# A change to a kernel

A Trainium2 kernel in raw Bass. Each change is traced through the code before it is run; then its result is given, and at the end why.

## The inputs

From the reference program:

~~~python
kernel_name = 'mk_lm_tower_d1_tok_ids1024_r4_bf1a18'
~~~

The reference program's inputs, by name, type and shape:

~~~text
x: int32 [4, 1024]
L0_tok_emb_table: float32 [50257, 256]
L0_attn_norm1_w: float32 [256]
L0_attn_norm1_b: float32 [256]
L0_attn_wq: float32 [256, 256]
L0_attn_bq: float32 [256]
L0_attn_wk: float32 [256, 256]
L0_attn_bk: float32 [256]
L0_attn_wv: float32 [256, 256]
L0_attn_bv: float32 [256]
L0_attn_wg: float32 [256, 256]
L0_attn_bg: float32 [256]
L0_attn_wo: float32 [256, 256]
L0_attn_bo: float32 [256]
L0_attn_gn_w: float32 [256]
L0_attn_gn_b: float32 [256]
L0_attn_norm2_w: float32 [256]
L0_attn_norm2_b: float32 [256]
L0_attn_w_in: float32 [256, 1364]
L0_attn_b_in: float32 [1364]
L0_attn_w_out: float32 [682, 256]
L0_attn_b_out: float32 [256]
L0_ffn_gate_w: float32 [256, 32]
L0_ffn_gate_b: float32 [32]
L0_ffn_w1: float32 [32, 256, 1024]
L0_ffn_b1: float32 [32, 1024]
L0_ffn_w2: float32 [32, 1024, 256]
L0_ffn_b2: float32 [32, 256]
~~~

## The kernel

This version passes the check below. Parts that the changes do not touch are left out, as marked.

~~~python
import concourse.bass as bass
from concourse import mybir
from contextlib import ExitStack
import numpy as np
f32 = mybir.dt.float32
f32r = mybir.dt.float32r
bf16 = mybir.dt.bfloat16
i32 = mybir.dt.int32
u32 = mybir.dt.uint32
ALU = mybir.AluOpType
ACT = mybir.ActivationFunctionType
AX = mybir.AxisListType
P = 128
B, S, D = 4, 1024, 256
T = B * S
KD = D // P
H, HD = 16, 16
J = 4
GT = J * P
G = T // GT
HID = 682
NH = -(-HID // P)
HW = [min(P, HID - n * P) for n in range(NH)]
E, F, C = 32, 1024, 308
MF = F // P
SP_ = 104
SJ = 3
CP = SP_ * SJ
ROW = D + 2
EPS = 1e-5
DUMP = CP
V_N1W, V_N1B, V_BQ, V_BK, V_BG, V_GNW, V_GNB, V_N2W, V_N2B = range(0, 18, 2)
V_BU = 18
V_BGL = V_BU + NH
V_ALL = V_BGL + NH
# ... lines 36 to 43 left out
K_TOK = K_IOTA + E
K_PAR = K_TOK + 8
K_ALL = K_PAR + 4
def shape_constants():
    c = np.zeros((P, K_ALL), np.float32)
    p = np.arange(P)
    pos = np.arange(S, dtype=np.float32)
    inv = np.power(np.float32(10000.0), (np.float32(-2.0) * np.arange(D // 2, dtype=np.float32) / np.float32(D))).astype(np.float32)
    ang = (pos[:, None] * inv[None, :]).astype(np.float32).astype(np.float64)
# ... lines 53 to 64 left out
    c[:, K_IOTA:K_TOK] = np.arange(E)[None, :]
# ... lines 66 to 68 left out
    empty[:, :, D] = (T + np.arange(CP, dtype=np.int32).reshape(SP_, SJ)).astype(np.int32).view(np.float32)
    return c, empty
def build(nc, idx, emb, consts, empty, vecs, rows, wq, wk, wv, wg, wo, w_in, w_out, gate_w, gate_b, w1, b1, w2, b2,
          out, xe):
    ctx = ExitStack()
    with ctx:
# ... lines 75 to 82 left out
        gb = sb("gb", [P, E])
        B1 = sb("B1", [P, E, MF])
        B2 = sb("B2", [P, E, KD])
# ... lines 86 to 90 left out
        Wout = sb("Wout", [P, NH, D])
        Gw = sb("Gw", [P, KD, E])
        strict = sb("strict", [P, P], bf16)
        ones = sb("ones", [P, P], bf16)
# ... lines 95 to 113 left out
        gateT = sb("gateT", [P, KD, GT])
# ... lines 115 to 122 left out
        gnT = sb("gnT", [P, KD, GT])
# ... lines 124 to 126 left out
        prodT = sb("prodT", [P, NH, GT])
        hf = sb("hf", [P, J, D])
        pl = sb("pl", [P, J, 2, ROW])
        emptyrow = pl[0:SP_, :, :, :].rearrange("p j k n -> p (j k n)")[:, 0:SJ * ROW]
        xtT = sb("xtT", [P, KD, GT])
        lgs = sb("lgs", [P, J, E])
        oh = sb("oh", [P, J * 2, E])
        ohc = sb("ohc", [P, J * 2, E])
        osum = sb("osum", [P, J, E], bf16)
        oacc = sb("oacc", [P, E], bf16)
        osg = sb("osg", [P, E])
        slot = sb("slot", [P, J * 2], i32)
# ... lines 139 to 141 left out
        idf = sb("idf", [P, J, 2])
# ... lines 143 to 147 left out
        st_h, st_2, st_3 = (tiny(24).rearrange("p (j n) -> p j n", j=J) for _ in range(3))
        mv_h, mv_2, mv_3 = (tiny(8).rearrange("p (j n) -> p j n", j=J) for _ in range(3))
        ve_h, r1, va_h, r2, ve_2, r_2, ve_3, r_3, dl, ed, den, wt1 = (tiny(J) for _ in range(12))
        gsum, gvar, grst = (tiny(64) for _ in range(3))
        pos, slf, over = (tiny(J * 2) for _ in range(3))
# ... lines 153 to 158 left out
        xeh, xel = (sb(n, [P, KD, CP], f32r) for n in ("xeh", "xel"))
        he = sb("he", [P, 2, CP])
        heh, hel = (sb(n, [P, MF, CP], f32r) for n in ("heh", "hel"))
        yT = sb("yT", [P, KD, CP])
        yw = sb("yw", [SP_, SJ, D])
        bank = [ctx.enter_context(nc.psum_tensor(f"bank{n}", [P, 512], f32)) for n in range(8)]
# ... lines 165 to 168 left out
        slots_empty = sem("slots_empty")
        first_idx_in, idx_in, emb_landed = sem("first_idx_in"), sem("idx_in"), sem("emb_landed")
# ... lines 171 to 183 left out
        gnT_full, gnT_taken, gg_set = sem("gnT_full"), sem("gnT_taken"), sem("gg_set")
        wo_full, wo_taken = sem("wo_full"), sem("wo_taken")
        stats_2, ve_2_set, r_2_set, x2n_set = (sem(n) for n in ("stats_2", "ve_2_set", "r_2_set", "x2n_set"))
        x2T_full, x2T_taken = sem("x2T_full"), sem("x2T_taken")
        u_full, u_taken, g_full, prod_set = sem("u_full"), sem("u_taken"), sem("g_full"), sem("prod_set")
        hx_add, hx_set = sem("hx_add"), sem("hx_set")
        o_full, hf_set, out_done = sem("o_full"), sem("hf_set"), sem("out_done")
        stats_3, ve_3_set, r_3_set, xt_set = (sem(n) for n in ("stats_3", "ve_3_set", "r_3_set", "xt_set"))
        xtT_full, xtT_taken = sem("xtT_full"), sem("xtT_taken")
        lg_full, lg_taken = sem("lg_full"), sem("lg_taken")
        top_set, dl_set, ed_set, oh_set, osum_set = (sem(n) for n in ("top_set", "dl_set", "ed_set", "oh_set", "osum_set"))
        route = sem("route")
        cnt_full, cnt_taken = sem("cnt_full"), sem("cnt_taken")
        oacc_set, slot_set, wt_set = sem("oacc_set"), sem("slot_set"), sem("wt_set")
        scattered = sem("scattered")
# ... lines 199 to 211 left out
        def wait(eng, s, n):
            if isinstance(n, int) and n <= 0:
                return
            eng.wait_ge(s, n)
        def wait_apart(eng, s, n):
            wait(eng, s, n)
            if not isinstance(n, int):
                eng.sem_inc(passed, 1)
        def own_columns(j, g, n):
            whole = vz[:, j, g * 256:g * 256 + 16]
            return bass.AP(whole.tensor, whole.offset, [list(whole.ap[0]), [256, n], [4 * HD + HD, 4], [1, HD]])
        def steps(eng, step):
            step(0, 0, True, False, True, 0)
            step(1, 1, True, True, True, 0)
            with eng.Fori(0, (G - 4) // 2) as i:
                for r in range(2):
                    step(i * 2 + (2 + r), r, True, True, True, i + 1)
            step(G - 2, 0, True, True, True, G // 2 - 1)
            step(G - 1, 1, True, True, False, G // 2 - 1)
            step(G, 0, False, True, False, G // 2)
        def experts(eng, part):
            part(0, 0, True, False, 1)
            part(1, 1, False, False, 1)
            with eng.Fori(0, (E - 4) // 2) as i:
                for r in range(2):
                    part(i * 2 + (2 + r), r, False, False, i + 2)
            part(E - 2, 0, False, False, E // 2)
            part(E - 1, 1, False, True, E // 2)
        @block.sync
        def _(sp):
            sp.dma_start(idxg[:, :], idx[0]).then_inc(first_idx_in, 16)
            sp.dma_start(const[:, :], consts).then_inc(in_small, 16)
            sp.dma_start(vec[:, :], vecs).then_inc(in_small, 16)
            sp.dma_start(row[:, :, :], rows.partition_broadcast(P)).then_inc(in_small, 16)
            sp.dma_start(gb[:, :], gate_b.partition_broadcast(P)).then_inc(in_small, 16)
            sp.dma_start(Gw[:, :, :], gate_w.rearrange("(k p) n -> p k n", p=P)).then_inc(in_small, 16)
            for dst, src in ((Wq, wq), (Wk, wk), (Wg, wg), (Wv, wv), (Wo, wo)):
                sp.dma_start(dst[:, :, :], src.rearrange("(k p) n -> p k n", p=P)).then_inc(in_w, 16)
            sp.dma_start(Win[:, :, :], w_in.rearrange("(k p) n -> p k n", p=P)).then_inc(in_ffn, 16)
            full = HID // P
            sp.dma_start(Wout[:, 0:full, :], w_out[0:full * P, :].rearrange("(k p) n -> p k n", p=P)).then_inc(in_ffn, 16)
            sp.dma_start(Wout[0:HID - full * P, full, :], w_out[full * P:HID, :]).then_inc(in_ffn, 16)
            sp.dma_start(emptyrow, empty.rearrange("p j n -> p (j n)")).then_inc(in_empty, 16)
            sp.dma_start(B1[:, :, :], b1).then_inc(in_moe, 16)
# ... lines 256 to 262 stand in the diff
            sp.dma_start(out[T:T + DUMP, :].rearrange("(p j) d -> p (j d)", p=SP_), emptyrow[:, 0:SJ * D]).then_inc(slots_empty, 16)
            out_g = out[0:T, :].rearrange("(g j p) d -> g p j d", j=J, p=P)
            def step(s, par, first, second, ahead, seq):
                if second:
                    wait(sp, hf_set, 2 * s)
                    sp.dma_start(out_g[s - 1], hf[:, :, :]).then_inc(out_done, 16)
            steps(sp, step)
            sp.wait_ge(scattered, 16 * 2 * J * G)
            xe_e = xe.rearrange("(e p j) n -> e p j n", e=E, p=SP_)
            def part(e, b, first, last, n):
                if first:
                    sp.dma_start(xr[0][:, :, :], xe_e[0]).then_inc(xr_in[0], 16)
                if last:
                    return
                if not first:
                    wait(sp, xeT_full, KD * e)
                    wait(sp, meta_set, e)
                sp.dma_start(xr[1 - b][:, :, :], xe_e[e + 1]).then_inc(xr_in[1 - b], 16)
                wait(sp, w1l_set, KD * (e + 1))
                sp.dma_start(W1[:, :, :], w1[e + 1]).then_inc(w1_in, 16)
                wait(sp, w2l_set, KD * (e + 1))
                sp.dma_start(W2[:, :, :], w2[e + 1]).then_inc(w2_in, 16)
            experts(sp, part)
            sp.wait_ge(out_done, 16 * G)
        @block.gpsimd
        def _(pool):
            def gather(g):
                wait_apart(pool, h_set, g)
                if not (isinstance(g, int) and g == 0):
# ... lines 292 to 295 left out
                for j in range(J):
                    pool.indirect_dma_start(emb_in[:, j, :], None, emb,
                                            bass.IndirectOffsetOnAxis(ap=idxg[:, j:j + 1], axis=0)).then_inc(emb_landed, 16)
            def head(g, par):
                wait_apart(pool, emb_landed, 16 * J * (g + 1))
                pool.tensor_tensor(hres[par][:, :, :], emb_in[:, :, :], pe_tab[:, J * par:J * par + J, :],
                                   ALU.add).then_inc(h_set, 1)
            def head_roots(g, par):
                wait_apart(pool, stats_h, g + 1)
                pool.tensor_scalar(ve_h, mv_h[:, :, 1], EPS, None, ALU.add).then_inc(ve_h_set, 1)
# ... lines 306 to 308 left out
                pool.tensor_tensor(va_h, r1, r1, ALU.mult).then_inc(va_h_set, 1)
                wait_apart(pool, va_h_set, 3 * g + 1)
                pool.tensor_tensor(va_h, va_h, mv_h[:, :, 1], ALU.mult).then_inc(va_h_set, 1)
                wait_apart(pool, va_h_set, 3 * g + 2)
                pool.tensor_scalar(va_h, va_h, EPS, None, ALU.add).then_inc(va_h_set, 1)
                wait_apart(pool, va_h_set, 3 * g + 3)
                pool.tensor_tensor(r2, va_h, half[:, 0:J], ALU.pow).then_inc(r2_set, 1)
            def a_plus_bo(g, par):
                wait_apart(pool, an_set, g + 1)
                pool.tensor_tensor(a[par][:, :, :], a[par][:, :, :],
                                   row[:, 1, :].unsqueeze(1).to_broadcast([P, J, D]), ALU.add).then_inc(abo_set, 1)
            gather(0)
            pool.memset(half[:, :], -0.5).then_inc(consts_set, 1)
            pool.memset(euler[:, :], float(np.e)).then_inc(consts_set, 1)
            pool.memset(ones[:, :], 1.0).then_inc(consts_set, 1)
            pool.memset(oacc[:, :], 0.0).then_inc(consts_set, 1)
            pool.wait_ge(consts_set, 4)
            pool.wait_ge(in_small, 16 * 5)
            head(0, 0)
# ... lines 328 to 333 stand in the diff
                    wait_apart(pool, wo_taken, 2 * s)
                    wait_apart(pool, out_done, 16 * p)
                    wait_apart(pool, xt_set, p)
                    pool.tensor_tensor(hf[:, :, :], hres[1 - par][:, :, :], a[1 - par][:, :, :], ALU.add).then_inc(hx_add, 1)
# ... lines 338 to 343 stand in the diff
                        gather(s + 2)
                    head_roots(s + 1, 1 - par)
                if first:
                    for n in range(2):
                        wait_apart(pool, gvar_set, 2 * s + n + 1)
                        gv = gvar[:, 32 * n:32 * n + 32]
                        pool.tensor_scalar(gv, gv, 1.0 / HD, EPS, ALU.mult, ALU.add).then_inc(gve_set, 1)
                        wait_apart(pool, gve_set, 2 * s + n + 1)
                        pool.tensor_tensor(grst[:, 32 * n:32 * n + 32], gv, half[:, 0:32], ALU.pow).then_inc(grst_set, 1)
                if ahead:
                    a_plus_bo(s + 1, 1 - par)
                if second:
                    wait_apart(pool, stats_3, s)
                    pool.tensor_scalar(ve_3, mv_3[:, :, 1], EPS, None, ALU.add).then_inc(ve_3_set, 1)
                    wait_apart(pool, ve_3_set, s)
                    pool.tensor_tensor(r_3, ve_3, half[:, 0:J], ALU.pow).then_inc(r_3_set, 1)
                    wait_apart(pool, dl_set, s)
                    pool.tensor_tensor(ed, euler[:, :], dl, ALU.pow).then_inc(ed_set, 1)
                if first:
                    wait_apart(pool, stats_2, s + 1)
# ... lines 364 to 379 stand in the diff
                wait_apart(pool, xr_in[b], 16 * n)
                wait_apart(pool, added, 16 * SJ * e)
                pool.tensor_copy(meta[b][:, :, :], xr[b][:, :, D:ROW]).then_inc(meta_set, 1)
                wait_apart(pool, meta_set, e + 1)
                wait_apart(pool, yt_taken, SJ * (e + 1))
                for j in range(SJ):
                    pool.indirect_dma_start(
                        out, bass.IndirectOffsetOnAxis(ap=meta[b][:, j, 0:1].bitcast(i32), axis=0),
                        yw[:, j, :], None, compute_op=ALU.add).then_inc(added, 16)
            experts(pool, part)
            pool.wait_ge(added, 16 * SJ * E)
        @block.scalar
        def _(act):
# ... lines 393 to 395 left out
            def normed(g, par):
                wait(act, a_set, g + 1)
                wait(act, r2_set, g + 1)
                for j in range(J):
                    last = act.activation(an[:, j, :], a[par][:, j, :], ACT.Copy, scale=r2[:, j:j + 1])
# ... lines 401 to 408 left out
            def step(s, par, first, second, ahead, seq):
                p = s - 1
                def u(j):
                    if not second:
                        return
                    wait(act, u_full, NH * p + j + 1)
                    wait(act, prod_set, NH * p + max(j - 1, 0))
                    w = HW[j]
                    act.activation(su[0:w, j % 2, :], bank[4][0:w, :], ACT.Silu,
                                   bias=vec[0:w, V_BU + j:V_BU + j + 1]).then_inc(u_taken, 1)
# ... lines 419 to 431 left out
                if second:
# ... lines 433 to 436 left out
                if first:
# ... lines 438 to 441 left out
                    wait(act, gg_set, 2 * s)
                    for m in range(KD):
                        wait(act, gate_full, KD * s + m + 1)
                        act.activation(gateT[:, m, :], bank[4 + m][:, :], ACT.Silu, bias=vcol(V_BG + m)).then_inc(gate_taken, 1)
# ... lines 446 to 461 left out
                if ahead:
                    normed(s + 1, 1 - par)
                if first:
                    for m in range(KD):
                        wait(act, gnT_full, KD * s + m + 1)
                        act.activation(gnT[:, m, :], bank[m][:, :], ACT.Identity,
                                       scale=vcol(V_GNW + m), bias=vcol(V_GNB + m)).then_inc(gnT_taken, 1)
                if ahead:
                    xT(s + 1)
                if second:
                    for k in range(KD):
                        wait(act, xtT_full, KD * p + k + 1)
                        act.activation(xtT[:, k, :], bank[4 + k][:, :], ACT.Copy).then_inc(xtT_taken, 1)
            steps(act, step)
            act.wait_ge(in_moe, 32)
            def part(e, b, first, last, n):
                def xe_high(e):
                    for k in range(KD):
                        wait(act, xeT_full, KD * e + k + 1)
                        act.activation(xeh[:, k, :], bank[4 + k][:, 0:CP], ACT.Copy).then_inc(xeh_set, 1)
# ... lines 482 to 501 left out
                for m in range(MF):
                    wait(act, h1_full, MF * e + m + 1)
                    wait(act, hel_set, MF * e + m - 1 if m > 1 or not first else 0)
                    act.activation(he[:, m % 2, :], bank[m % 4][:, 0:CP], ACT.Gelu,
# ... lines 506 to 515 left out
            def B1_col(e, m):
                return B1[:, :, :].rearrange("p e m -> p (e m)")[:, bass.ds(e * MF + m, 1)]
            experts(act, part)
        @block.vector
        def _(dve):
            dve.memset(vz[:, :, :], 0.0).then_inc(strict_set, 1)
            dve.wait_ge(in_small, 16 * 5)
            dve.tensor_copy(strict[:, :], const[:, K_STRICT:K_IOTA]).then_inc(strict_set, 1)
            dve.tensor_copy(tokf[:, :], tok0).then_inc(strict_set, 1)
            dve.wait_ge(consts_set, 4)
            def stats(x, st, mv, done, n_bn):
                for j in range(J):
                    last = dve.bn_stats(st[:, j, :], x[:, j, :])
                last.then_inc(bn, 1)
                merge(st, mv, done, n_bn)
# ... lines 531 to 535 left out
            def bn_count(s, first, second, ahead, which):
                n = 1 + (3 * s - 1 if not (isinstance(s, int) and s == 0) else 0)
                if isinstance(s, int) and s == G:
                    n = 1 + 3 * s - 2
                order = [ahead, second, first]
                return n + sum(order[:which + 1])
            def head_stats(g, par, n_bn):
                wait(dve, h_set, g + 1)
                stats(hres[par], st_h, mv_h, stats_h, n_bn)
            def head_norm(g, par):
                wait(dve, r1_set, g + 1)
                wait(dve, hx_add, g - 1)
                for j in range(J):
                    last = dve.tensor_scalar(a[par][:, j, :], hres[par][:, j, :], mv_h[:, j, 0:1], r1[:, j:j + 1],
                                             ALU.subtract, ALU.mult)
# ... lines 551 to 556 stand in the diff
                    if not second:
                        return
                    w = HW[j]
                    wait(dve, g_full, NH * p + j + 1)
                    wait(dve, u_taken, NH * p + j + 1)
                    dve.scalar_tensor_tensor(prodT[0:w, j, :], bank[5][0:w, :], vec[0:w, V_BGL + j:V_BGL + j + 1],
                                             su[0:w, j % 2, :], ALU.add, ALU.mult).then_inc(prod_set, 1)
                def mask(c):
                    if not first:
                        return
                    for q in range(4):
                        wait(dve, sc_full, 16 * s + 4 * c + q + 1)
                        dve.tensor_tensor(sm[:, q, :, :], bank[q][:, :].rearrange("p (h n) -> p h n", h=4),
                                          causal.unsqueeze(1).to_broadcast([P, 4, P]), ALU.mult).then_inc(sc_masked, 1)
                def next_state(c):
# ... lines 572 to 574 left out
                    if par == 0 and c == 0:
                        dve.tensor_tensor(state[:, :], bank[7][:, 0:D], bd_tab, ALU.mult).then_inc(state_set, 1)
                        return
                    dve.tensor_tensor(stmp[:, :], bank[7][:, 0:D], state[:, :], ALU.add).then_inc(kv_added, 1)
                    dve.wait_ge(kv_added, seq * 7 + (4 * par + c))
                    dve.tensor_tensor(state[:, :], stmp[:, :], bd_tab, ALU.mult).then_inc(state_set, 1)
                def gn_mean(n):
# ... lines 582 to 586 left out
                    dve.tensor_reduce(gs, r4, AX.X, ALU.add).then_inc(gsum_set, 1)
                    wait(dve, gsum_set, 2 * s + n + 1)
                    dve.scalar_tensor_tensor(r4, gs.unsqueeze(2).to_broadcast([P, 32, HD]), -1.0 / HD, r4,
                                             ALU.mult, ALU.add).then_inc(xc_set, 1)
                def gn_var(n):
# ... lines 592 to 594 left out
                    if n == 0:
                        wait(dve, grst_set, 2 * s)
                    dve.tensor_reduce(gvar[:, 32 * n:32 * n + 32],
                                      sq[:, :, :].rearrange("p j (h d) -> p (j h) d", h=H), AX.X, ALU.add).then_inc(gvar_set, 1)
                if first:
                    for n in range(4):
                        w, m = n // 2, n % 2
                        wait(dve, qk_full, 4 * s + n + 1)
                        dve.scalar_tensor_tensor(
                            (qT, kT)[w][:, m, :].rearrange("p (j n) -> p j n", j=J),
                            bank[n][:, :].rearrange("p (j n) -> p j n", j=J),
# ... lines 606 to 611 stand in the diff
                            last = dve.tensor_tensor(own_columns(2 * i + jj, 0, 4),
                                                     bank[i][:, jj * D:(jj + 1) * D].rearrange("p (g r d) -> p g r d", g=4, r=4),
                                                     row[:, 0, :].rearrange("p (g r d) -> p g r d", g=4, r=4), ALU.add)
                        last.then_inc(v_taken, 1)
                glu(0)
                mask(0)
                glu(1)
                if ahead:
                    head_stats(s + 1, 1 - par, bn_count(s, first, second, ahead, 0))
                next_state(0)
                mask(1)
                glu(2)
                next_state(1)
                mask(2)
                glu(3)
                gn_mean(0)
                next_state(2)
                mask(3)
                gn_var(0)
                next_state(3)
                gn_mean(1)
                gn_var(1)
                glu(4)
                if ahead:
                    head_norm(s + 1, 1 - par)
                glu(5)
                if first:
                    for n in range(2):
                        wait(dve, grst_set, 2 * s + n + 1)
                        dve.tensor_tensor(gn[:, 2 * n:2 * n + 2, :].rearrange("p j (h d) -> p (j h) d", h=H),
# ... lines 642 to 650 stand in the diff
                        dve.wait_ge(hf_set, 2 * p + i + 1)
                        for j in (2 * i, 2 * i + 1):
# ... lines 653 to 662 stand in the diff
                    wait(dve, scattered, 16 * 2 * J * p)
                    for j in range(J):
                        last = dve.tensor_scalar(pl[:, j, :, 0:D], hf[:, j, :].unsqueeze(1).to_broadcast([P, 2, D]),
                                                 mv_3[:, j, 0:1], r_3[:, j:j + 1], ALU.subtract, ALU.mult)
                    last.then_inc(xt_set, 1)
                def residual(i):
                    if not first:
                        return
                    if i == 0:
                        wait(dve, abo_set, s + 1)
                    wait(dve, wo_full, 2 * s + i + 1)
# ... lines 674 to 679 stand in the diff
                                      gb[:, :].unsqueeze(1).to_broadcast([P, J, E]), ALU.add).then_inc(lg_taken, 1)
                    wait_apart(dve, lg_taken, s)
                    for j in range(J):
                        last = dve.max(m8[:, j, :], lgs[:, j, :])
                    last.then_inc(top_set, 1)
                    wait(dve, top_set, 2 * p + 1)
                    dve.tensor_tensor(dl, m8[:, :, 1], m8[:, :, 0], ALU.subtract).then_inc(dl_set, 1)
                    for j in range(J):
                        last = dve.max_index(i8[:, j, :], m8[:, j, :], lgs[:, j, :])
                    last.then_inc(top_set, 1)
                    wait(dve, top_set, 2 * p + 2)
                    dve.tensor_copy(idf[:, :, :], i8[:, :, 0:2]).then_inc(route, 1)
                    dve.wait_ge(route, 7 * p + 1)
                    dve.tensor_tensor(oh[:, :, :], iota.unsqueeze(1).to_broadcast([P, J * 2, E]),
                                      idf[:, :, :].rearrange("p j k -> p (j k)").unsqueeze(2).to_broadcast([P, J * 2, E]),
                                      ALU.is_equal).then_inc(oh_set, 1)
# ... lines 696 to 705 stand in the diff
                    dve.wait_ge(route, 7 * p + 2)
                    dve.reciprocal(wt1, den).then_inc(route, 1)
                    dve.wait_ge(route, 7 * p + 3)
                    dve.tensor_copy(pl[:, :, 0, D + 1], wt1)
                    dve.tensor_tensor(pl[:, :, 1, D + 1], ed, wt1, ALU.mult)
# ... lines 711 to 730 stand in the diff
                        last = dve.tensor_scalar(x2n[:, j, :], a[par][:, j, :], mv_2[:, j, 0:1], r_2[:, j:j + 1],
# ... lines 732 to 737 stand in the diff
                        wait(dve, xeh_set, KD * e + k + 1)
                        dve.tensor_tensor(xel[:, k, :], bank[4 + k][:, 0:CP], xeh[:, k, :].bitcast(f32),
                                          ALU.subtract).then_inc(xel_set, 1)
                def w1_low(e):
                    for k in range(KD):
                        wait(dve, w1h_set, KD * e + k + 1)
                        dve.tensor_tensor(W1l[:, k, :], W1[:, k, :], W1h[:, k, :].bitcast(f32),
                                          ALU.subtract).then_inc(w1l_set, 1)
                def w2_low(e, k):
                    wait(dve, w2h_set, KD * e + k + 1)
                    t = slice(4 * k, 4 * k + 4)
# ... lines 749 to 761 left out
                for k in range(KD):
# ... lines 763 to 767 left out
                    dve.tensor_scalar(yT[:, k, :], bank[6 + k][:, 0:CP],
                                      B2[:, :, :].rearrange("p e k -> p (e k)")[:, bass.ds(e * KD + k, 1)], None,
                                      ALU.add).then_inc(y_taken, 1)
# ... lines 771 to 773 left out
        def _(pe):
            pe.wait_ge(in_small, 16 * 5)
            pe.wait_ge(strict_set, 3)
            pe.wait_ge(consts_set, 4)
            def mm(o, l, r, start, stop, loose=False):
                return pe.matmul(o, l, r, start=start, stop=stop, skip_group_check=loose)
            def xT(g):
                wait(pe, an_set, g + 1)
                wait(pe, ret_taken, J * g)
                wait(pe, state_set, J * g)
                for k in range(KD):
                    for j in range(J):
                        last = pe.transpose(bank[6 + k][:, j * P:(j + 1) * P], an[:, j, k * P:(k + 1) * P], ident)
# ... lines 787 to 792 stand in the diff
                    if not second:
                        return
                    w = HW[j]
                    if j == 0:
                        wait(pe, x2T_taken, KD * s)
                        if first:
                            wait(pe, gate_taken, KD * (s + 1))
                        else:
                            wait(pe, lg_taken, p)
                            wait(pe, cnt_taken, p)
                    wait(pe, u_taken, NH * p + j)
                    for k in range(KD):
                        last = mm(bank[4][0:w, :], Win[:, k, j * P:j * P + w], x2T[:, k, :], k == 0, k == KD - 1)
                    last.then_inc(u_full, 1)
                    wait(pe, prod_set, NH * p + j)
                    for k in range(KD):
                        last = mm(bank[5][0:w, :], Win[:, k, HID + j * P:HID + j * P + w], x2T[:, k, :], k == 0, k == KD - 1)
                    last.then_inc(g_full, 1)
                def score(c, q):
# ... lines 812 to 820 left out
                    for n in range(4):
                        last = mm(bank[q][:, n * P:(n + 1) * P], kX[rows_, n, q // 2, t], qT[rows_, q // 2, t], True, True)
                    last.then_inc(sc_full, 1)
                def chunk(c):
                    t = slice(c * P, (c + 1) * P)
                    empty_state = par == 0 and c == 0
                    if c > 0:
                        wait(pe, ret_taken, J * s + c)
                    if not empty_state:
                        wait(pe, state_set, J * s + c)
                        for m in range(KD):
                            mm(bank[6][:, m * P:(m + 1) * P], qT[:, m, t], state[:, m * P:(m + 1) * P], m == 0, False, True)
                    for m in range(KD):
                        last = mm(bank[7][:, m * P:(m + 1) * P], ktok[:, c, m * P:(m + 1) * P], own_columns(c, 2 * m, 2),
                                  True, True)
                    last.then_inc(kv_full, 1)
                    for q in range(4):
                        wait(pe, sc_masked, 16 * s + 4 * c + q + 1)
                        for n in range(4):
                            h = 4 * q + n
                            last = mm(bank[6][:, h // 4 * 64:h // 4 * 64 + 64], sm[:, q, n, :], vz[:, c, h * 64:h * 64 + 64],
                                      empty_state and q == 0 and n == 0, q == 3 and n == 3, True)
                        if q == 3:
                            last.then_inc(ret_full, 1)
                        if c < J - 1:
                            score(c + 1, q)
                if first:
                    wait(pe, xT_taken, KD * (s + 1))
                    for n in range(4):
                        W, m = (Wq, Wk)[n // 2], n % 2
                        if n == 0:
                            wait(pe, gnT_taken, KD * s)
                        if n == 2:
                            wait(pe, wo_taken, 2 * s)
# ... lines 855 to 860 stand in the diff
                        for j in range(J):
                            last = pe.transpose(bank[6 + k][:, j * P:(j + 1) * P], x2n[:, j, k * P:(k + 1) * P], ident)
                        last.then_inc(x2T_full, 1)
                if first:
                    wait(pe, lg_taken, p)
                    wait(pe, cnt_taken, p)
                    for m in range(KD):
                        for k in range(KD):
                            last = mm(bank[4 + m][:, :], Wg[:, k, m * P:(m + 1) * P], xnT[:, k, :], k == 0, k == KD - 1)
                        last.then_inc(gate_full, 1)
                    for i in range(2):
                        wait(pe, qk_taken, 4 * s + i + 1)
                        for jj in range(2):
                            j = 2 * i + jj
                            for k in range(KD):
                                last = mm(bank[i][:, jj * D:(jj + 1) * D], xnT[:, k, j * P:(j + 1) * P], Wv[:, k, :],
# ... lines 877 to 879 left out
                    for i in range(2):
                        for jj in range(2):
                            j = 2 * i + jj
                            for m in range(KD):
                                last = pe.transpose(bank[2 + i][:, jj * D + m * P:jj * D + (m + 1) * P],
                                                    kT[:, m, j * P:(j + 1) * P], ident)
                        last.then_inc(kt_full, 1)
                if second and isinstance(s, int) and s == 1 or not isinstance(s, int):
                    pe.wait_ge(in_ffn, 48)
                glu(0)
                if first:
                    wait(pe, kX_set, 4 * (s + 1))
                    for q in range(4):
                        score(0, q)
                    if second:
                        wait(pe, x2T_taken, KD * s)
                    wait(pe, kt_taken, 2 * (s + 1))
                    wait(pe, v_taken, 2 * (s + 1))
                for c in range(J):
                    if c < J - 1:
                        glu(c + 1)
                    if first:
# ... lines 902 to 919 stand in the diff
                    for m in range(KD):
# ... lines 921 to 926 stand in the diff
                    wait(pe, gg_set, KD * (s + 1))
                    for m in range(KD):
                        last = mm(bank[2 + j // 2][:, j % 2 * D:(j % 2 + 1) * D], gnT[:, m, j * P:(j + 1) * P], Wo[:, m, :],
                                  m == 0, m == KD - 1)
                    if j % 2:
                        last.then_inc(wo_full, 1)
                if ahead:
# ... lines 934 to 939 stand in the diff
                    for k in range(KD):
# ... lines 941 to 965 stand in the diff
                    wait(pe, yt_taken, SJ * (e - 1) if not first or e else 0)
                    for k in range(KD):
                        for j in range(SJ):
                            ins = pe.transpose(bank[4 + k][:, j * SP_:(j + 1) * SP_], xr[b][:, j, k * P:(k + 1) * P],
                                               const[0:SP_, K_ID:K_ID + SP_])
                        ins.then_inc(xeT_full, 1)
                def to_tokens(e):
                    wait(pe, y_taken, KD * (e + 1))
                    wait(pe, xel_set, KD * (e + 2) if not last or not same(e) else KD * E)
                    for j in range(SJ):
# ... lines 976 to 979 left out
                def same(x):
                    return isinstance(x, int) and x == E - 1
                def product(o, high, low, n, steps):
                    for k in range(steps):
                        n(k)
                        (ah, bh), (al, bl) = high(k), low(k)
                        for t, (x, y) in enumerate(((ah, bh), (ah, bl), (al, bh))):
                            ins = mm(o, x, y, k == 0 and t == 0, k == steps - 1 and t == 2)
# ... lines 988 to 992 left out
                for m in range(MF):
                    wait(pe, h1_taken, MF * e + m - 3 if m > 3 or not first else 0)
                    t = slice(m * P, (m + 1) * P)
                    product(bank[m % 4][:, 0:CP], lambda k: (W1h[:, k, t], xeh[:, k, :]),
# ... lines 997 to 1002 left out
                for k in range(KD):
# ... lines 1004 to 1007 left out
                    product(bank[6 + k][:, 0:CP], lambda m: (W2h[:, m, t], heh[:, m, :]),
# ... lines 1009 to 1013 left out
def kernel(**x):
# ... lines 1015 to 1024 left out
    vecs = np.concatenate(
        [columns(get(A + n), KD) for n in ("norm1_w", "norm1_b", "bq", "bk", "bg", "gn_w", "gn_b", "norm2_w", "norm2_b")]
        + [columns(b_in[:HID], NH), columns(b_in[HID:], NH)], axis=1)
    arrays = {
        "idx": get("x").reshape(G, J, P).transpose(0, 2, 1),
# ... lines 1030 to 1034 left out
        "w1": get(M + "w1").reshape(E, KD, P, F).transpose(0, 2, 1, 3),
        "b1": get(M + "b1").reshape(E, MF, P).transpose(2, 0, 1),
        "w2": get(M + "w2").reshape(E, MF, P, D).transpose(0, 2, 1, 3),
        "b2": get(M + "b2").reshape(E, KD, P).transpose(2, 0, 1),
# ... lines 1039 to 1043 left out
    xe = nc.dram_tensor("xe", [E * CP, ROW], f32, kind="Internal").ap()
    build(nc, *args, out, xe)
    r = _run(nc, [arrays], core_ids=[0])
    return r.results[0]["out"][:T].reshape(B, S, D)
~~~

## The check

Each version is built for the chip and then run in the instruction-level simulator with its race detector on. The run must end, and the outputs must be finite and agree with the reference within bounds. A version can fail by a data race, a semaphore race, a deadlock, NaN or inf, wrong values, a read of memory that it has not written, or a refusal by the build. The simulator fills memory that was never written with NaN and refuses most reads of bytes that still belong to an earlier tile.

## Change 1, to the kernel above

~~~diff
--- before.py
+++ after.py
@@ -256,7 +256,7 @@
             sp.dma_start(B2[:, :, :], b2).then_inc(in_moe, 16)
             sp.dma_start(W1[:, :, :], w1[0]).then_inc(w1_in, 16)
             sp.dma_start(W2[:, :, :], w2[0]).then_inc(w2_in, 16)
-            sp.wait_ge(emb_landed, 16 * J)
+            sp.wait_ge(emb_landed, 16 * 2 * J)
             sp.wait_ge(in_empty, 16)
             sp.dma_start(xe.rearrange("(e p j) n -> p e (j n)", e=E, p=SP_),
                          emptyrow.unsqueeze(1).to_broadcast([SP_, E, SJ * ROW])).then_inc(slots_empty, 16)
@@ -328,6 +328,17 @@
             gather(1)
             head_roots(0, 0)
             a_plus_bo(0, 0)
+            def scatter(s):
+                if isinstance(s, int) and s < 2:
+                    return
+                pool.wait_ge(slots_empty, 32)
+                wait_apart(pool, slot_set, s - 1)
+                wait_apart(pool, wt_set, s - 1)
+                for j in range(J):
+                    for k in range(2):
+                        pool.indirect_dma_start(
+                            xe, bass.IndirectOffsetOnAxis(ap=slot[:, 2 * j + k:2 * j + k + 1], axis=0),
+                            pl[:, j, k, :], None, bounds_check=E * CP - 1, oob_is_err=False).then_inc(scattered, 16)
             def step(s, par, first, second, ahead, seq):
                 p = s - 1
                 if second:
@@ -338,6 +349,7 @@
                     wait_apart(pool, hx_add, s)
                     pool.tensor_tensor(hf[:, :, :], hf[:, :, :], row[:, 2, :].unsqueeze(1).to_broadcast([P, J, D]),
                                        ALU.add).then_inc(hx_set, 1)
+                scatter(s)
                 if ahead:
                     head(s + 1, 1 - par)
                     if not isinstance(s, int) or s + 2 < G:
@@ -364,16 +376,8 @@
                     pool.tensor_scalar(ve_2, mv_2[:, :, 1], EPS, None, ALU.add).then_inc(ve_2_set, 1)
                     wait_apart(pool, ve_2_set, s + 1)
                     pool.tensor_tensor(r_2, ve_2, half[:, 0:J], ALU.pow).then_inc(r_2_set, 1)
-                if second:
-                    pool.wait_ge(slots_empty, 32)
-                    wait_apart(pool, slot_set, s)
-                    wait_apart(pool, wt_set, s)
-                    for j in range(J):
-                        for k in range(2):
-                            pool.indirect_dma_start(
-                                xe, bass.IndirectOffsetOnAxis(ap=slot[:, 2 * j + k:2 * j + k + 1], axis=0),
-                                pl[:, j, k, :], None, bounds_check=E * CP - 1, oob_is_err=False).then_inc(scattered, 16)
             steps(pool, step)
+            scatter(G + 1)
             def part(e, b, first, last, n):
                 if first:
                     pool.wait_ge(out_done, 16 * G)
@@ -551,6 +555,24 @@
                 last.then_inc(a_set, 1)
             head_stats(0, 0, 1)
             head_norm(0, 0)
+            def place_rows(s):
+                if isinstance(s, int) and s < 2:
+                    return
+                q = s - 2
+                wait(dve, cnt_full, q + 1)
+                dve.tensor_tensor(ohc[:, :, :].rearrange("p (j k) e -> p j k e", k=2),
+                                  bank[5][:, 0:J * E].rearrange("p (j e) -> p j e", j=J).unsqueeze(2).to_broadcast([P, J, 2, E]),
+                                  oh[:, :, :].rearrange("p (j k) e -> p j k e", k=2), ALU.mult).then_inc(cnt_taken, 1)
+                dve.tensor_reduce(osg[:, :], osum[:, :, :].rearrange("p j e -> p e j"), AX.X, ALU.add).then_inc(route, 1)
+                dve.wait_ge(cnt_taken, q + 1)
+                dve.tensor_reduce(pos, ohc[:, :, :], AX.X, ALU.add).then_inc(route, 1)
+                dve.wait_ge(route, 7 * q + 5)
+                dve.tensor_tensor(oacc[:, :], oacc[:, :], osg[:, :], ALU.add).then_inc(oacc_set, 1)
+                dve.scalar_tensor_tensor(slf, idf[:, :, :].rearrange("p j k -> p (j k)"), float(CP), pos,
+                                         ALU.mult, ALU.add).then_inc(route, 1)
+                dve.tensor_scalar(over, pos, float(C), 1e6, ALU.is_ge, ALU.mult).then_inc(route, 1)
+                dve.wait_ge(route, 7 * q + 7)
+                dve.tensor_tensor(slot[:, :], slf, over, ALU.add).then_inc(slot_set, 1)
             def step(s, par, first, second, ahead, seq):
                 p = s - 1
                 def glu(j):
@@ -606,6 +628,8 @@
                             vec[:, (V_BQ, V_BK)[w] + m:(V_BQ, V_BK)[w] + m + 1],
                             (q_tab, k_tab)[w][:, m, :].unsqueeze(1).to_broadcast([P, J, P]),
                             ALU.add, ALU.mult).then_inc(qk_taken, 1)
+                place_rows(s)
+                if first:
                     for i in range(2):
                         wait(dve, v_full, 2 * s + i + 1)
                         for jj in range(2):
@@ -642,9 +666,19 @@
                                           ret[:, 2 * n:2 * n + 2, :].rearrange("p j (h d) -> p (j h) d", h=H),
                                           grst[:, 32 * n:32 * n + 32].unsqueeze(2).to_broadcast([P, 32, HD]),
                                           ALU.mult).then_inc(gn_set, 1)
+                def gated():
+                    if not first:
+                        return
+                    for m in range(KD):
+                        wait(dve, gnT_taken, KD * s + m + 1)
+                        dve.tensor_tensor(gnT[:, m, :], gnT[:, m, :], gateT[:, m, :], ALU.mult).then_inc(gg_set, 1)
+                if not second:
+                    gated()
                 if second:
                     wait(dve, hx_set, s)
                     for i in range(2):
+                        if i == 1:
+                            gated()
                         wait(dve, o_full, 2 * p + i + 1)
                         dve.tensor_tensor(hf[:, 2 * i:2 * i + 2, :], bank[4 + i][:, :].rearrange("p (j d) -> p j d", j=2),
                                           hf[:, 2 * i:2 * i + 2, :], ALU.add).then_inc(hf_set, 1)
@@ -653,10 +687,6 @@
                             last = dve.bn_stats(st_3[:, j, :], hf[:, j, :])
                     last.then_inc(bn, 1)
                     merge(st_3, mv_3, stats_3, bn_count(s, first, second, ahead, 1))
-                if first:
-                    for m in range(KD):
-                        wait(dve, gnT_taken, KD * s + m + 1)
-                        dve.tensor_tensor(gnT[:, m, :], gnT[:, m, :], gateT[:, m, :], ALU.mult).then_inc(gg_set, 1)
                 if second:
                     wait(dve, r_3_set, s)
                     dve.wait_ge(slots_empty, 32)
@@ -674,6 +704,10 @@
                     dve.tensor_tensor(a[par][:, 2 * i:2 * i + 2, :], bank[2 + i][:, :].rearrange("p (j d) -> p j d", j=2),
                                       a[par][:, 2 * i:2 * i + 2, :], ALU.add).then_inc(wo_taken, 1)
                 residual(0)
+                residual(1)
+                if first:
+                    wait(dve, wo_taken, 2 * s + 2)
+                    stats(a[par], st_2, mv_2, stats_2, bn_count(s, first, second, ahead, 2))
                 if second:
                     wait(dve, lg_full, s)
                     dve.tensor_tensor(lgs[:, :, :], bank[4][:, 0:J * E].rearrange("p (j e) -> p j e", j=J),
@@ -696,10 +730,6 @@
                     wait(dve, oh_set, s)
                     o4 = oh[:, :, :].rearrange("p (j k) e -> p j k e", k=2)
                     dve.tensor_tensor(osum[:, :, :], o4[:, :, 0, :], o4[:, :, 1, :], ALU.add).then_inc(osum_set, 1)
-                residual(1)
-                if first:
-                    wait(dve, wo_taken, 2 * s + 2)
-                    stats(a[par], st_2, mv_2, stats_2, bn_count(s, first, second, ahead, 2))
                 if second:
                     wait(dve, ed_set, s)
                     dve.tensor_scalar(den, ed, 1.0, None, ALU.add).then_inc(route, 1)
@@ -711,20 +741,6 @@
                     dve.tensor_copy(pl[:, :, :, D].bitcast(i32), tokf[:, :].rearrange("p (j k) -> p j k", k=2)).then_inc(wt_set, 1)
                     wait(dve, wt_set, s)
                     dve.tensor_scalar(tokf[:, :], tokf[:, :], float(GT), None, ALU.add)
-                    wait(dve, cnt_full, s)
-                    dve.tensor_tensor(ohc[:, :, :].rearrange("p (j k) e -> p j k e", k=2),
-                                      bank[5][:, 0:J * E].rearrange("p (j e) -> p j e", j=J).unsqueeze(2).to_broadcast([P, J, 2, E]),
-                                      oh[:, :, :].rearrange("p (j k) e -> p j k e", k=2), ALU.mult).then_inc(cnt_taken, 1)
-                    dve.tensor_reduce(osg[:, :], osum[:, :, :].rearrange("p j e -> p e j"), AX.X, ALU.add).then_inc(route, 1)
-                    dve.wait_ge(cnt_taken, s)
-                    dve.tensor_reduce(pos, ohc[:, :, :], AX.X, ALU.add).then_inc(route, 1)
-                    dve.wait_ge(route, 7 * p + 5)
-                    dve.tensor_tensor(oacc[:, :], oacc[:, :], osg[:, :], ALU.add).then_inc(oacc_set, 1)
-                    dve.scalar_tensor_tensor(slf, idf[:, :, :].rearrange("p j k -> p (j k)"), float(CP), pos,
-                                             ALU.mult, ALU.add).then_inc(route, 1)
-                    dve.tensor_scalar(over, pos, float(C), 1e6, ALU.is_ge, ALU.mult).then_inc(route, 1)
-                    dve.wait_ge(route, 7 * p + 7)
-                    dve.tensor_tensor(slot[:, :], slf, over, ALU.add).then_inc(slot_set, 1)
                 if first:
                     wait(dve, r_2_set, s + 1)
                     for j in range(J):
@@ -732,6 +748,7 @@
                                                  ALU.subtract, ALU.mult)
                     last.then_inc(x2n_set, 1)
             steps(dve, step)
+            place_rows(G + 1)
             def part(e, b, first, last, n):
                 def xe_low(e):
                     for k in range(KD):
@@ -787,6 +804,19 @@
                     last.then_inc(xT_full, 1)
             xT(0)
             pe.wait_ge(in_w, 16 * 5)
+            def count(s):
+                if isinstance(s, int) and s < 2:
+                    return
+                wait(pe, osum_set, s - 1)
+                wait(pe, oacc_set, s - 2)
+                wait(pe, xtT_taken, KD * (s - 1))
+                for j in range(J):
+                    o = bank[5][:, j * E:(j + 1) * E]
+                    mm(o, strict[:, :], osum[:, j, :], True, False)
+                    for i in range(j):
+                        mm(o, ones[:, :], osum[:, i, :], False, False)
+                    last = mm(o, ones[:, :], oacc[:, :], False, True)
+                last.then_inc(cnt_full, 1)
             def step(s, par, first, second, ahead, seq):
                 p = s - 1
                 def glu(j):
@@ -855,6 +885,7 @@
                         for k in range(KD):
                             last = mm(bank[n][:, :], W[:, k, m * P:(m + 1) * P], xnT[:, k, :], k == 0, k == KD - 1)
                         last.then_inc(qk_full, 1)
+                count(s)
                 if second:
                     wait(pe, x2n_set, s)
                     for k in range(KD):
@@ -902,18 +933,21 @@
                         chunk(c)
                 glu(NH - 2)
                 glu(NH - 1)
-                if second:
-                    wait(pe, u_taken, NH * s)
-                    for i in range(2):
-                        for jj in range(2):
-                            j = 2 * i + jj
-                            for n in range(NH):
-                                w = HW[n]
-                                if j == 0:
-                                    wait(pe, prod_set, NH * p + max(n + 1, NH - 1))
-                                last = mm(bank[4 + i][:, jj * D:(jj + 1) * D], prodT[0:w, n, j * P:(j + 1) * P],
-                                          Wout[0:w, n, :], n == 0, n == NH - 1)
-                        last.then_inc(o_full, 1)
+                def ffn_out(i):
+                    if not second:
+                        return
+                    if i == 0:
+                        wait(pe, u_taken, NH * s)
+                    for jj in range(2):
+                        j = 2 * i + jj
+                        for n in range(NH):
+                            w = HW[n]
+                            if j == 0:
+                                wait(pe, prod_set, NH * p + max(n + 1, NH - 1))
+                            last = mm(bank[4 + i][:, jj * D:(jj + 1) * D], prodT[0:w, n, j * P:(j + 1) * P],
+                                      Wout[0:w, n, :], n == 0, n == NH - 1)
+                    last.then_inc(o_full, 1)
+                ffn_out(0)
                 if first:
                     wait(pe, gn_set, 2 * (s + 1))
                     wait(pe, sc_masked, 16 * (s + 1))
@@ -921,6 +955,7 @@
                         for j in range(J):
                             last = pe.transpose(bank[m][:, j * P:(j + 1) * P], gn[:, j, m * P:(m + 1) * P], ident)
                         last.then_inc(gnT_full, 1)
+                ffn_out(1)
                 def out_proj(j):
                     if not first:
                         return
@@ -934,6 +969,7 @@
                     xT(s + 1)
                 out_proj(0)
                 out_proj(1)
+                out_proj(2)
                 if second:
                     wait(pe, xt_set, s)
                     wait(pe, hf_set, 2 * s)
@@ -941,25 +977,15 @@
                         for j in range(J):
                             last = pe.transpose(bank[4 + k][:, j * P:(j + 1) * P], pl[:, j, 0, k * P:(k + 1) * P], ident)
                         last.then_inc(xtT_full, 1)
-                out_proj(2)
+                out_proj(3)
                 if second:
                     wait(pe, xtT_taken, KD * s)
                     for j in range(J):
                         for k in range(KD):
                             last = mm(bank[4][:, j * E:(j + 1) * E], xtT[:, k, j * P:(j + 1) * P], Gw[:, k, :], k == 0, k == KD - 1)
                     last.then_inc(lg_full, 1)
-                out_proj(3)
-                if second:
-                    wait(pe, osum_set, s)
-                    wait(pe, oacc_set, p)
-                    for j in range(J):
-                        o = bank[5][:, j * E:(j + 1) * E]
-                        mm(o, strict[:, :], osum[:, j, :], True, False)
-                        for i in range(j):
-                            mm(o, ones[:, :], osum[:, i, :], False, False)
-                        last = mm(o, ones[:, :], oacc[:, :], False, True)
-                    last.then_inc(cnt_full, 1)
             steps(pe, step)
+            count(G + 1)
             def part(e, b, first, last, n):
                 def to_features(e, b, n):
                     wait(pe, xr_in[b], 16 * n)
~~~

### Trace

1. Hunks in order.
   - sync: the `emb_landed` wait goes from 64 to 128.
   - gpsimd: the scatter (`slot`, `pl`, `scattered`) leaves the end of step s and becomes `scatter(s)` after `hx_set`, with waits on s - 1; `scatter(G + 1)` is added.
   - vector: the slot arithmetic becomes `place_rows(s)` with q = s - 2, after the q/k evacuation; `place_rows(G + 1)` is added.
   - vector: `gated()` (gnT, `gg_set`) moves before the `hf` work, or between its halves.
   - vector: `residual(1)` and `stats_2` move ahead of the logits.
   - tensor: the count matmuls (bank 5) become `count(s)` after q/k; `count(G + 1)` is added.
   - tensor: `ffn_out` is split around the gnT transposes; `out_proj(2)` and `(3)` move one place earlier.

2. Can sync wait for ever on 128? `gather(0)` and `gather(1)` each add 16*4 = 64. Both are issued in the Pool prologue; `gather(1)` needs `h_set` 1, from `head(0)`, which needs `in_small` and `consts_set`. None of the printed requirements needs `slots_empty`. A later gather adds only after `h_set` 2, and `head(1)` itself waits for 128, so its increments cannot stand in. Closed.

3. Which group does each deferred piece serve? With G = 8, s = 0 and 1 return. At s = 2: `osum_set` >= 1, `oacc_set` >= 0, `xtT_taken` >= 2, q = 0, `cnt_full` >= 1, scatter `slot_set` >= 1, `wt_set` >= 1. In the loop the oacc wait is a register expression worth 0 on its first trip, met at once. At s = 5: osum 4, oacc 3, xtT 8, cnt 4. At s = 9: osum 8, oacc 7, xtT 16, cnt 8, slot 8. Groups 0 to 7 are served once each, and `scattered` ends at 16*2*4*8 = 1024, the total sync waits for.

4. Do the `route` numbers survive the split? Step 1 makes idf 1, den 2, reciprocal 3. Step 2's `place_rows` makes osg 4, pos 5, slf 6, over 7, with waits `7 * q + 5` = 5 and 7. Group 1 then makes 8 and waits `7 * p + 1` = 8. The order matches the old one, and the tail in step 9 reaches 56.

5. Is the deferred routing state overwritten before use? `oh`, `idf` and `osum` of group s - 2 are written in step s - 1. Their next writes stand after `place_rows(s)` on the VectorE queue, behind its wait for `route` 7q + 7, which covers its reads of all three. The PE reads `osum` and `oacc`; `place_rows(s)` waits for `cnt_full` s - 1 before either is rewritten. The reads of `pos` and `osg` keep their waits; `oh` and `idf` were already awaited through `oh_set` and `route` 7q+1. Nothing is left unordered.

6. `pl` and `slot` are read by the scatter DMA, now in flight across half a step. VectorE in step s runs `wait(dve, scattered, 16 * 2 * J * p)` before rewriting `pl`: at s = 2 it waits 128, exactly group 0, issued by `scatter(2)`. `slot` is rewritten in `place_rows(s + 1)`, after that wait. The Trainium skill's DMA page warns that DMAs sharing one semaphore can fill each other's counts. Here `scatter(s + 1)` needs `slot_set` s, which follows the wait, so the target is the sum of everything issued. `place_rows(9)` follows step 8's wait for 896.

7. Bank 5. Its last user before `count(s)` is the xtT transpose of step s - 1, read by ScalarE; `wait(pe, xtT_taken, KD * (s - 1))` closes that. In between the PE writes logits to bank 4, and q/k to banks 0 to 3. After the count, the gate matmuls wait for `cnt_taken` p = s - 1, which `place_rows(s)` supplies. At s = 8 there is no gate; `glu(0)` waits for `cnt_taken` 7, supplied by `place_rows(8)`. The count of step 9 is read before slots exist, hence before `xe` is loaded and expert transposes reach banks 4 and 5. The Trainium skill's PSUM page makes two engines on one bank and quadrant an error; each handover has a semaphore.

8. Can step s deadlock at the new place? The PE issues q/k, then `count(s)`; VectorE takes q/k, then waits for `cnt_full`. The count needs only step s - 1's osum and xtT, and `oacc` through `place_rows(s - 1)`. Pool's `scatter(s)` needs `slot_set` s - 1 and stands before `head(s + 1)`. VectorE first needs that head at `head_stats`, after `place_rows(s)` and `glu(1)`. No printed requirement of `place_rows(s)` needs Pool's head of step s. No cycle.

9. `gated()` and the ffn split. PE order is `ffn_out(0)`, gnT transposes, `ffn_out(1)`, xT, out_proj. VectorE order is gn, hf half 0, gated, hf half 1. Half 0 waits for `o_full` 2p + 1, issued before the transposes. Gated waits for `gnT_taken`; ScalarE gets there after `normed(s + 1)`, whose `a_set` comes from `head_norm`, earlier on VectorE. Half 1 waits for 2p + 2, issued by the PE after transposes needing only `gn_set`. Steps 0 and 8 take one branch each and call gated once or not usefully.

10. Does `ffn_out(1)` lack a bank 5 wait? The `if j == 0` wait lies in half 0, where n = 5 waits for `prod_set` NH*p + 6; the PE is in program order, so half 1 inherits it. Bank 4 is covered by `u_taken` NH*s.

11. Logits and residual. `residual(1)` waits for `wo_full` 2s + 2, from `out_proj(3)`, behind the xtT transposes, which need `xt_set` s and `hf_set` 2s. VectorE gives both before `residual(0)`. The logits still follow `xtT_taken`, and VectorE waits for `lg_full` afterwards. `bn_count` orders head, stats_3, stats_2; that order stays. Pool reaches `stats_2` after `dl_set`; VectorE gives `dl_set` before waiting on `r_2_set`, so Pool gets through.

12. `last.then_inc(bn, 1)` after the hf loop still names the `bn_stats` of j = 3, as `gated()` binds nothing outside itself. New operands are the old ones under the same names, and no buffer is added.

13. The riskiest new access is the deferred count in bank 5, between xtT and the gate; `xtT_taken` and `cnt_taken` close it on both sides. Next is the late scatter read of `pl`, closed by the `scattered` wait. Left-out ScalarE lines are unchanged and carry the remaining doubt. The forecast is a pass.

Verdict before the run: it passes the check (chance of passing: 88 in 100).

### Result

The version passed the check.

## Why change 1 passed

A near version deadlocked:

~~~text
DeadlockException: Deadlock detected!
simulate(): machine quiescent with 24 timeline(s) still parked — deadlock:
  Core 0: DVE waits for PE, PE waits for DVE.
  The program has branches, so an instruction said to be still to come may never run.
  Core 0: DVE is stuck at I-2201 (TensorTensor, kernel.py:634): v_full (Sem127) is 4 and must be >= 5. PE I-4332 (Matmult, kernel.py:795) would add 1, but comes 8 instructions after I-4320, where PE is stuck; 7 more instructions would add to it.
  Core 0: PE is stuck at I-4320 (Matmult, kernel.py:795): cnt_taken (Sem181) is 0 and must be >= 1. DVE I-2211 (TensorTensor, kernel.py:563) would add 1, but comes 6 instructions after 
~~~

From that version to this one:

~~~diff
--- before.py
+++ after.py
@@ -629,4 +629,6 @@
                             (q_tab, k_tab)[w][:, m, :].unsqueeze(1).to_broadcast([P, J, P]),
                             ALU.add, ALU.mult).then_inc(qk_taken, 1)
+                place_rows(s)
+                if first:
                     for i in range(2):
                         wait(dve, v_full, 2 * s + i + 1)
@@ -636,5 +638,4 @@
                                                      row[:, 0, :].rearrange("p (g r d) -> p g r d", g=4, r=4), ALU.add)
                         last.then_inc(v_taken, 1)
-                place_rows(s)
                 glu(0)
                 mask(0)
~~~

The fragile point is where `place_rows(s)` stands on VectorE. The tensor queue issues q/k, `count(s)`, then the gate matmuls behind `wait(pe, cnt_taken, p)`, and only after them the V matmuls that raise `v_full`. The sole source of `cnt_taken` is the `ohc` multiply in `place_rows`. In the passing version that call stands before `wait(dve, v_full, 2 * s + i + 1)`. It needs `cnt_full`, whose count matmuls precede the gate, so nothing circles back.

The near version put the call after the V evacuation. At s = 2 VectorE waited for `v_full` 2*2 + 0 + 1 = 5 with the value at 4. The PE waited for `cnt_taken` p = 1 with the value at 0. The message names exactly these two waits: the Matmult that would raise `v_full` comes 8 instructions after the one where the PE is stuck, and the VectorE instruction that would raise `cnt_taken` comes 6 instructions later in its own queue. Steps 0 and 1 escape because the waits there are for p <= 0.

The deciding rule comes from the code and the message: each queue runs its waits in program order, so an increment that stands behind a blocked wait cannot release the other queue. The near version's cycle lies in the program's own semaphores; its behaviour on a chip was not run.

The trace in hindsight. The forecast was right. Steps 7 and 8 decided it: step 7 has the gate waiting for `cnt_taken` s - 1 from `place_rows(s)`, and step 8 places that call right after the q/k evacuation, with nothing needed from later work. Neither names `v_full`, the other half of the cycle that the near version met, so "No cycle" was reached without testing the tightest ordering.

Step 9 is false in "transposes needing only `gn_set`": they also stand behind `wait(pe, sc_masked, 16 * (s + 1))`. The masks earlier on VectorE supply that, so the conclusion stands.

The pass settles, for the simulator, the doubt about left-out ScalarE lines in step 13.

To carry over. When a block that frees a PSUM bank is moved across an iteration, list which matmuls wait for its increment and which later matmuls stand behind them in the tensor queue, then check that the freeing block comes before the consumer's first wait for those later results.
